# A change to a kernel

A Trainium2 kernel in raw Bass. Each change is traced through the code before it is run; then its result is given, and at the end why.

## The inputs

From the reference program:

~~~python
kernel_name = 'mk_sandwich_d1_jaxref_r4_856e08'
~~~

The reference program's inputs, by name, type and shape:

~~~text
L0_attn_hidden_states: float32 [4, 1024, 512]
L0_attn_W_in: float32 [512, 2048]
L0_attn_b_in: float32 [2048]
L0_attn_conv_w: float32 [4, 1024]
L0_attn_conv_b: float32 [1024]
L0_attn_W_x: float32 [1024, 160]
L0_attn_W_dt: float32 [128, 1024]
L0_attn_b_dt: float32 [1024]
L0_attn_W_out: float32 [1024, 512]
L0_attn_b_out: float32 [512]
L0_attn_a_log: float32 [1024, 16]
L0_attn_d_param: float32 [1024]
L0_ffn_SU_ug: float32 [512]
L0_ffn_SU_dp: float32 [2048]
L0_ffn_Wscale_ug: float32 [4096]
L0_ffn_Wscale_dp: float32 [512]
L0_ffn_W_up: float32 [2048, 512]
L0_ffn_W_gate: float32 [2048, 512]
L0_ffn_W_down: float32 [512, 2048]
~~~

## The kernel

This version passes the check below. Parts that the changes do not touch are left out, as marked.

~~~python
import concourse.bass as bass
from concourse import mybir
from contextlib import ExitStack
F32 = mybir.dt.float32
F32R = mybir.dt.float32r
ALU = mybir.AluOpType
ACT = mybir.ActivationFunctionType
P = 128
DM, DI, NST, DTR, KC = 512, 1024, 16, 128, 4
FF = 2048
BATCH, SEQ = 4, 1024
TOK = BATCH * SEQ
EPS = 1e-5
BIG = 3.0e38
T = 256
TB = T // P
NCH = TOK // T
CPB = SEQ // T
KT = DM // P
DT = DI // P
HALO = KC - 1
def wait_first(eng, sem, value, passed):
# ... lines 23 to 194 stand in the diff
            return ctx.enter_context(nc.sbuf_tensor(name, shape, dt))
        def pb(name, shape):
# ... lines 197 to 205 stand in the diff
        ident = sb("ident", [P, P])
        b_in = sb("b_in", [P, 2 * DT])
        b_conv = sb("b_conv", [P, DT])
        b_dt = sb("b_dt", [P, DT])
        d_skip = sb("d_skip", [P, DT])
        b_out = sb("b_out", [P, DM])
# ... lines 212 to 221 stand in the diff
        xnT = [sb(f"xnT{i}", [P, KT, T]) for i in range(2)]
        hid = sb("hid", [P, DT, HALO + T])
# ... lines 224 to 230 stand in the diff
        bc = sb("bc", [TB * 2 * NST, P])
        bcT = [sb(f"bcT{i}", [P, TB, 2 * NST]) for i in range(2)]
        NBG = 2
# ... lines 234 to 250 stand in the diff
        pM = pb("pM", [P, 2, T])
        pF = pb("pF", [P, 2, T])
        pD = [pb(f"pD{i}", [P, DM]) for i in range(TB)]
# ... lines 254 to 263 left out
        tap_done = sem("tap_done"); tap_added = sem("tap_added"); conv_done = sem("conv_done"); gate_done = sem("gate_done")
# ... lines 265 to 268 left out
        prod_done = sem("prod_done"); dbx_done = sem("dbx_done"); half_done = sem("half_done"); scan_done = sem("scan_done")
        carry_done = sem("carry_done"); h_turned = sem("h_turned"); acc_done = sem("acc_done")
        x_turned = sem("x_turned"); xT_evac = sem("xT_evac"); fx_turned = sem("fx_turned"); fx_hi = sem("fx_hi"); fx_lo = sem("fx_lo")
# ... lines 272 to 278 stand in the diff
        SPARE = (NCH - 2) * HT
# ... lines 280 to 283 left out
        M_SEQ = [(kind, 0, i) for kind, i in M_AFTER_FRONT + M_DELTA]
        T_SEQ = [("x", 0, 0)]
        PIECES = [("hid", 0, dt) for dt in range(DT)]
        for c in range(LAST + 1):
            cur, front, back, ff = chunk(c), chunk(c + 1), chunk(c - 1), chunk(c - 2)
# ... lines 289 to 310 left out
        M_NO = {use: i for i, use in enumerate(M_SEQ)}
# ... lines 312 to 340 left out
        DVE_OUT = {12: 0, 16: 1}
# ... lines 342 to 347 stand in the diff
            for c in range(LAST + 1):
                for k in range(SLOTS):
# ... lines 350 to 353 left out
        def _(sp):
            def load_pieces(kind, j, pair):
                no = PIECE_NO[kind, j, 2 * pair]
                if no >= RING:
                    old = PIECES[no - RING]
                    wait_first(sp, m_filled, M_NO[old[0], old[1], old[2] // 2] + 1, sp_passed)
                for a in range(2):
                    unit = 2 * pair + a + (DT if kind == "gate" else 0)
                    sp.dma_start(w_in[(no + a) % RING][:, :, :], W["W_in"][unit, :, :, :]).then_inc(w_piece[(no + a) % RING], 16)
            def load_x(j):
                if j:
                    wait_first(sp, x_turned, j, sp_passed)
                sp.dma_start(xb[:, :, :], rows_of(x, j)).then_inc(x_in, 16)
            def load_ug(j, ft):
# ... lines 368 to 378 stand in the diff
                for tb in range(TB):
                    sp.dma_start(scratch_bc[j:j + 1, :, tb * P:(tb + 1) * P].rearrange("a n t -> (a n) t"),
                                 bc[2 * NST * tb:2 * NST * (tb + 1), :]).then_inc(bc_stored, 16)
            def b_rows(j, g):
                if g < 2:
                    wait_first(sp, bc_stored, 16 * TB * (j + 1), sp_passed)
                if NG * j + g >= 2:
                    wait_first(sp, dbx_done, j * NST + NBG * (g - 1), sp_passed)
                sp.dma_start(bb[g % 2][:, :, :],
                             scratch_bc[j:j + 1, NBG * g:NBG * (g + 1), :].broadcast_to([P, NBG, T])).then_inc(bb_in[g % 2], 16)
# ... lines 389 to 414 stand in the diff
            def slot(c, k, cur, front, back, ff, fold):
# ... lines 416 to 429 left out
                if front is not None:
                    if k == 25:
                        store_bc(front)
                    if k == 27:
# ... lines 434 to 439 stand in the diff
                    load_res(back)
# ... lines 441 to 454 left out
        def _(pe):
# ... lines 456 to 527 left out
            def turn_rows(j):
                begin_m(("turn", j, 0))
                pe.transpose(pM[0:TB * 2 * NST, 1, 0:P], bcT[j % 2][:, :, :].rearrange("p a n -> p (a n)"), ident[:, :])
                for tb in range(TB):
                    mm = pe.transpose(pM[:, 0, tb * P:(tb + 1) * P], dt_rows[:, tb, :], ident[:, :])
                mm.then_inc(m_filled, 1)
            def dt_proj(j, pair):
                begin_m(("dt", j, pair))
                for a in range(2):
                    dt = 2 * pair + a
                    mm = pe.matmul(pM[:, a, :], w_dt[:, dt * P:(dt + 1) * P], dtin[:, :], start=True, stop=True)
                mm.then_inc(m_filled, 1)
            def out_proj(j, steps):
                for i in steps:
                    tb, dt = divmod(i, DT)
                    if dt == 0:
# ... lines 544 to 549 stand in the diff
                        mm.then_inc(m_filled, 1)
            PASSES = ((0, 0), (0, 1), (1, 0))
            def up_gate(j, ft):
                no = j * HT + ft
                pe.wait_ge(ug_in[no % 2], 16 * (no // 2 + 1))
                if ft == 0:
# ... lines 556 to 561 stand in the diff
                    for kt in range(KT):
                        for i, (a, b) in enumerate(PASSES):
                            mm = pe.matmul(gate_up_bank(no)[:, which, :], wug[no % 2][:, 2 * which + a, kt, :], fxT[b][:, kt, :],
                                           start=(kt == 0 and i == 0), stop=(kt == KT - 1 and i == len(PASSES) - 1))
                mm.then_inc(ug_mm, 1)
            def down(j, ft):
# ... lines 568 to 572 left out
                split = (prod_hi[no % 2], prod_lo[no % 2])
                for tb in range(TB):
                    for i, (a, b) in enumerate(PASSES):
# ... lines 576 to 582 stand in the diff
                        turn_x(front)
                    if fold is not None:
# ... lines 585 to 635 left out
            def front0():
                pe.wait_ge(loaded, 16 * NLOAD)
# ... lines 638 to 648 stand in the diff
            def full(use):
                act.wait_ge(m_filled, M_NO[use] + 1)
            def normalise(w, dst, src, j, done):
                act.wait_ge(shift_done[w], j + 1)
                for tb in range(TB):
                    act.activation(dst[:, tb, :], src[:, tb, :], ACT.Identity, scale=rstd[w][:, tb:tb + 1],
                                   bias=shift[w][:, tb:tb + 1]).then_inc(done, 1)
            def xT(j):
                act.wait_ge(x_turned, j + 1)
# ... lines 658 to 665 stand in the diff
                    act.activation(fxT[0][:, 2 * i:2 * i + 2, :].rearrange("p k t -> p (k t)"), hT[:, i * DM:(i + 1) * DM],
                                   ACT.Copy).then_inc(fx_hi, 1)
# ... lines 668 to 675 left out
            def conv_taps(j, dt):
                if dt == 0 and j >= 2:
                    act.wait_ge(y_gated, j - 1)
                act.wait_ge(m_evac, M_NO["hid", j, dt // 2] + 1)
                if DT * j + dt >= 2:
                    act.wait_ge(tap_added, HALO * (DT * j + dt - 1))
                act.activation(conv[j % 2][:, dt, :], hid[:, dt, HALO:], ACT.Identity, scale=taps[:, dt, HALO:HALO + 1],
                               bias=b_conv[:, dt:dt + 1])
                for k in range(HALO):
                    e = act.activation(tap[dt % 2][:, k, :], hid[:, dt, k:k + T], ACT.Copy, scale=taps[:, dt, k:k + 1])
                e.then_inc(tap_done, 1)
# ... lines 687 to 711 left out
            def exps(c, n, quarters):
                for q in quarters:
# ... lines 714 to 719 left out
                    for i in range(DQ):
                        dt = DQ * q + i
                        e = act.activation(da[q % 2][:, i, 1:], delta[c % 2][:, dt, 1:], ACT.Exp, scale=a_neg[:, dt, n:n + 1])
                    e.then_inc(da_done, 1)
# ... lines 724 to 729 stand in the diff
                    e = act.activation(gate[:, dt, :], pM[:, a, :], ACT.Identity, bias=b_in[:, DT + dt:DT + dt + 1])
                e.then_inc(m_evac, 1)
# ... lines 732 to 740 left out
            def high(j, ft):
                no = j * HT + ft
                act.wait_ge(p_done, no + 1)
                if no >= 2:
                    act.wait_ge(down_mm, no - 1)
                act.activation(prod_hi[no % 2][:, :], prod[no % 2][:, :], ACT.Copy).then_inc(p_hi, 1)
# ... lines 747 to 752 left out
            def slot(c, k, cur, front, back, ff, fold):
                n, s = divmod(k, 2)
                if k == 0 and front is not None:
# ... lines 756 to 775 stand in the diff
                    down_evac(fold)
                if k == 10 and fold is not None:
# ... lines 778 to 808 left out
            def front0():
                act.wait_ge(loaded, 16 * NLOAD)
                act.activation(a_neg[:, :, :], a_neg[:, :, :], ACT.Exp).then_inc(setup_a, 1)
                normalise("x", xb, xb, 0, xn_done)
# ... lines 813 to 821 stand in the diff
                    dt_proj(0, pair)
# ... lines 823 to 828 left out
        def _(dve):
# ... lines 830 to 841 left out
            def z_stats(j):
                dve.wait_ge(z_evac, TB * (j + 1))
# ... lines 844 to 850 stand in the diff
                dve.tensor_tensor(ob[:, tb, :], pM[:, :, :].rearrange("p a t -> p (a t)"), b_out[:, :], ALU.add).then_inc(m_evac, 1)
            def o_stats(j, tb):
                dve.wait_ge(m_evac, M_NO["out", j, tb] + 1)
                dve.bn_stats(stats["o"][:, tb, :], ob[:, tb, :]).then_inc(stats_done["o"], 1)
                wait_first(dve, stats_done["o"], TB * j + tb + 1, dve_passed)
# ... lines 856 to 861 stand in the diff
                        dve.wait_ge(dbx_done, NST * c + 1)
# ... lines 863 to 869 left out
                tiles = slice(q * DQ, (q + 1) * DQ)
                row = lambda t: t.rearrange("p d t -> p (d t)")
                dve.wait_ge(da_done, NQ * (NST * c + n) + q + 1)
                dve.tensor_tensor_scan(row(h[n % 2][:, tiles, :]), row(da[q % 2][:, :, :]), row(dbx[n % 2][:, tiles, :]), 0.0,
                                       ALU.mult, ALU.add).then_inc(scan_done, 1)
            def add_h(c, n, tb):
# ... lines 876 to 881 stand in the diff
                    dve.wait_ge(acc_done, i - TB + 1)
                    dve.scalar_tensor_tensor(acc[c % 2][:, tb, :], hT[:, :], cn, acc[c % 2][:, tb, :],
# ... lines 884 to 890 left out
            def f_low(j):
                for i in range(2):
                    dve.wait_ge(fx_hi, 2 * j + i + 1)
                    part = lambda t: t[:, 2 * i:2 * i + 2, :].rearrange("p k t -> p (k t)")
                    dve.tensor_tensor(part(fxT[1]), hT[:, i * DM:(i + 1) * DM], part(fxT[0]).bitcast(F32),
                                      ALU.subtract).then_inc(fx_lo, 1)
            def silu_up(j, ft):
# ... lines 898 to 901 left out
# ... lines 902 to 908 stand in the diff
                if k == 1:
                    if ff is not None:
# ... lines 911 to 935 left out
            def front0():
# ... lines 937 to 940 left out
                dve.wait_ge(loaded, 16 * NLOAD)
# ... lines 942 to 948 stand in the diff
            def moments(w, j):
                wait_first(pool, mv_done[w], TB * (j + 1), pool_passed)
                pool.tensor_scalar(veps[w][:, :], mv[w][:, :, 1], EPS, 1.0, ALU.add, ALU.mult).then_inc(veps_done[w], 1)
                pool.wait_ge(veps_done[w], j + 1)
                pool.tensor_tensor(rstd[w][:, :], veps[w][:, :], half[:, :], ALU.pow).then_inc(rstd_done[w], 1)
                pool.wait_ge(rstd_done[w], j + 1)
                pool.tensor_tensor(mrs[w][:, :], mv[w][:, :, 0], rstd[w][:, :], ALU.mult).then_inc(mrs_done[w], 1)
                wait_first(pool, mrs_done[w], j + 1, pool_passed)
                pool.tensor_scalar(shift[w][:, :], mrs[w][:, :], -1.0, 0.0, ALU.mult, ALU.add).then_inc(shift_done[w], 1)
            def make_u(c, i):
                tiles = slice(i * DT // 2, (i + 1) * DT // 2)
# ... lines 960 to 1024 left out
            def gating(j):
                pool.wait_ge(y_skip, DT * (j + 1))
# ... lines 1027 to 1033 stand in the diff
                        pool.wait_ge(tap_added, no)
                    pool.tensor_tensor(conv[j % 2][:, dt, :], conv[j % 2][:, dt, :], tap[dt % 2][:, k, :], ALU.add).then_inc(tap_added, 1)
# ... lines 1036 to 1091 left out
            def front0():
                pool.memset(hid[:, :, 0:HALO], 0.0).then_inc(halo_done, 1)
                pool.memset(half[:, :], -0.5).then_inc(setup_p, 1)
# ... lines 1095 to 1104 stand in the diff
_INS = ['L0_attn_hidden_states', 'L0_attn_W_in', 'L0_attn_b_in', 'L0_attn_conv_w', 'L0_attn_conv_b', 'L0_attn_W_x',
# ... lines 1106 to 1108 left out
def kernel(**inputs):
# ... lines 1110 to 1113 left out
    arrays, W = {}, {}
    def give(name, a):
        a = np.ascontiguousarray(a)
        arrays[f"in_{name}"] = a
        W[name] = nc.dram_tensor(f"in_{name}", a.shape, mybir.dt.from_np(a.dtype), kind="ExternalInput").ap()
# ... lines 1119 to 1134 left out
    h = np.ones((1, 1), np.float32)
# ... lines 1136 to 1148 stand in the diff
~~~

## The check

Each version is built for the chip and then run in the instruction-level simulator with its race detector on. The run must end, and the outputs must be finite and agree with the reference within bounds. A version can fail by a data race, a semaphore race, a deadlock, NaN or inf, wrong values, a read of memory that it has not written, or a refusal by the build. The simulator fills memory that was never written with NaN and refuses most reads of bytes that still belong to an earlier tile.

## Change 1, to the kernel above

~~~diff
--- before.py
+++ after.py
@@ -23,172 +23,24 @@
     eng.wait_ge(sem, value)
     eng.sem_inc(passed, 1)
 HT = FF // P
-def hadamard_block(nc, W, scratch_ug, scratch_wd):
-    ctx = ExitStack()
-    with ctx:
-        def sb(name, shape, dt=F32):
-            return ctx.enter_context(nc.sbuf_tensor(name, shape, dt))
-        def sem(name):
-            return ctx.enter_context(nc.semaphore(name))
-        TILES = 16
-        JOBS = (("up", (4, 8)), ("gate", (4, 8)), ("down", (1, 2, 4, 8)))
-        buf = [sb(f"had{i}", [P, TILES, DM]) for i in range(4)]
-        GROUP = 4
-        NS = 3
-        NG = len(JOBS) * TILES // GROUP
-        hi = [sb(f"split_hi{i}", [P, GROUP, DM], F32R) for i in range(NS)]
-        lo = [sb(f"split_lo{i}", [P, GROUP, DM], F32R) for i in range(NS)]
-        full = [sb(f"full{i}", [P, DM]) for i in range(2)]
-        h128 = sb("h128", [P, P])
-        su_ug = sb("su_ug", [P, KT])
-        su_dp = sb("su_dp", [P, HT])
-        scale_ug = sb("scale_ug", [P, 2 * HT])
-        gate_up = sb("gate_up", [P, HT])
-        row_scale = sb("row_scale", [P, HT])
-        wscale = sb("wscale", [P, DM])
-        ps = [ctx.enter_context(nc.psum_tensor(f"had_ps{i}", [P, DM], F32)) for i in range(4)]
-        w_in = [sem(f"hw_in{i}") for i in range(len(JOBS))]
-        small_in = sem("small_in")
-        su_done = sem("su_done"); rows_done = sem("rows_done")
-        plus_done = sem("plus_done"); minus_done = sem("minus_done")
-        mm_done = sem("mm_done")
-        full_done = sem("full_done"); hi_done = sem("hi_done"); lo_done = sem("lo_done")
-        stored = [sem(f"had_stored{i}") for i in range(NS)]
-        plan = []
-        for j, (name, strides) in enumerate(JOBS):
-            chain = [j]
-            for s in range(len(strides)):
-                chain.append(3 if s % 2 == 0 else j)
-            plan.append(chain)
-        before = [sum(len(s) for _, s in JOBS[:j]) for j in range(len(JOBS) + 1)]
-        CUT = 3
-        block = ctx.enter_context(nc.Block())
-        def tile_of(i):
-            j, r = divmod(i, TILES)
-            return (j, r // KT + r % KT * KT) if j < 2 else (j, r)
-        def split_out(t, i):
-            j = i // TILES
-            g = t[i // GROUP % NS]
-            if j < 2:
-                return g[:, :, :].rearrange("p a (k m) -> p k a m", k=KT)[:, i % GROUP, :, :]
-            return g[:, i % GROUP, :]
-        def as_tiles(v, j):
-            return v.rearrange("p (a m) -> p a m", a=4) if j < 2 else v
-        def wait_buffer(eng, i):
-            g = i // GROUP
-            if i % GROUP == 0 and g >= NS:
-                eng.wait_ge(stored[g % NS], 32 * (g // NS))
-        def halves(t, stride):
-            v = t[:, :, :].rearrange("p (g two s) m -> p g two (s m)", two=2, s=stride)
-            return v[:, :, 0, :], v[:, :, 1, :]
-        @block.sync
-        def _(sp):
-            for dst, src in ((h128[:, :], W["h128"]), (su_ug[:, :], W["SU_ug"]), (su_dp[:, :], W["SU_dp"]),
-                             (scale_ug[:, :], W["Wscale_ug"]),
-                             (wscale[:, :], W["Wscale_dp"].rearrange("(a n) -> a n", a=1).broadcast_to([P, DM]))):
-                sp.dma_start(dst, src).then_inc(small_in, 16)
-            for j, name in enumerate(("W_up", "W_gate")):
-                sp.dma_start(buf[j][:, :, :].rearrange("p (k q) m -> p k (q m)", k=KT),
-                             W[name].rearrange("(k p) f -> p k f", p=P)).then_inc(w_in[j], 16)
-            sp.dma_start(buf[2][:, :, :], W["W_down"].rearrange("(k p) m -> p k m", p=P)).then_inc(w_in[2], 16)
-            for g in range(NG):
-                j, q = divmod(g, TILES // GROUP)
-                for s, (t, done) in enumerate(((hi, hi_done), (lo, lo_done))):
-                    sp.wait_ge(done, GROUP * (g + 1))
-                    if j < 2:
-                        dst = scratch_ug[GROUP * q:GROUP * (q + 1), :, 2 * j + s, :].rearrange("a p m -> p a m")
-                    else:
-                        dst = scratch_wd[GROUP * q:GROUP * (q + 1), :, s, :].rearrange("a p m -> p a m")
-                    sp.dma_start(dst, t[g % NS][:, :, :].bitcast(F32)).then_inc(stored[g % NS], 16)
-            for i in range(NS):
-                sp.wait_ge(stored[i], 32 * NG // NS)
-        def butterflies(eng, j, s, mine):
-            stride = JOBS[j][1][s]
-            src, dst = buf[plan[j][s]], buf[plan[j][s + 1]]
-            if s == 0:
-                eng.wait_ge(w_in[j], 16)
-            done = before[j] + s
-            if done:
-                eng.wait_ge(plus_done, done)
-                eng.wait_ge(minus_done, done)
-            (s0, s1), (d0, d1) = halves(src, stride), halves(dst, stride)
-            cut = stride * DM * CUT // 8
-            if mine == "plus":
-                eng.tensor_tensor(d0, s0, s1, ALU.add)
-                eng.tensor_tensor(d1[:, :, 0:cut], s0[:, :, 0:cut], s1[:, :, 0:cut], ALU.subtract).then_inc(plus_done, 1)
-            else:
-                eng.tensor_tensor(d1[:, :, cut:], s0[:, :, cut:], s1[:, :, cut:], ALU.subtract).then_inc(minus_done, 1)
-        @block.vector
-        def _(dve):
-            dve.wait_ge(small_in, 80)
-            dve.tensor_scalar(su_ug[:, :], su_ug[:, :], float(DM) ** -0.5, None, ALU.mult).then_inc(su_done, 1)
-            dve.tensor_scalar(su_dp[:, :], su_dp[:, :], 0.5 * float(FF) ** -0.5, None, ALU.mult).then_inc(su_done, 1)
-            dve.tensor_tensor(gate_up[:, :], scale_ug[:, 0:HT], scale_ug[:, HT:], ALU.mult).then_inc(su_done, 1)
-            dve.wait_ge(su_done, 3)
-            dve.tensor_tensor(row_scale[:, :], su_dp[:, :], gate_up[:, :], ALU.mult).then_inc(rows_done, 1)
-            def lows(j, tiles):
-                for r in tiles:
-                    i = j * TILES + r
-                    dve.wait_ge(hi_done, i + 1)
-                    dve.scalar_tensor_tensor(split_out(lo, i), as_tiles(ps[i % 4][:, :], j), su_ug[:, r % KT:r % KT + 1],
-                                             split_out(hi, i).bitcast(F32), ALU.mult, ALU.subtract).then_inc(lo_done, 1)
-            butterflies(dve, 0, 0, "plus")
-            butterflies(dve, 0, 1, "plus")
-            butterflies(dve, 1, 0, "plus")
-            butterflies(dve, 1, 1, "plus")
-            lows(0, range(TILES))
-            butterflies(dve, 2, 0, "plus")
-            lows(1, range(0, 8))
-            butterflies(dve, 2, 1, "plus")
-            lows(1, range(8, 16))
-            butterflies(dve, 2, 2, "plus")
-            butterflies(dve, 2, 3, "plus")
-            dve.wait_ge(rows_done, 1)
-            for t in range(TILES):
-                i = 2 * TILES + t
-                dve.wait_ge(mm_done, i + 1)
-                if t >= 2:
-                    dve.wait_ge(lo_done, i - 1)
-                dve.scalar_tensor_tensor(full[t % 2][:, :], ps[i % 4][:, :], row_scale[:, t:t + 1], wscale[:, :],
-                                         ALU.mult, ALU.mult).then_inc(full_done, 1)
-                if t:
-                    dve.wait_ge(hi_done, i)
-                    dve.tensor_tensor(split_out(lo, i - 1), full[(t - 1) % 2][:, :], split_out(hi, i - 1).bitcast(F32),
-                                      ALU.subtract).then_inc(lo_done, 1)
-            i = 3 * TILES - 1
-            dve.wait_ge(hi_done, i + 1)
-            dve.tensor_tensor(split_out(lo, i), full[(TILES - 1) % 2][:, :], split_out(hi, i).bitcast(F32),
-                              ALU.subtract).then_inc(lo_done, 1)
-        @block.gpsimd
-        def _(pool):
-            for j in range(len(JOBS)):
-                for s in range(len(JOBS[j][1])):
-                    butterflies(pool, j, s, "minus")
-        @block.tensor
-        def _(pe):
-            pe.wait_ge(small_in, 80)
-            for i in range(len(JOBS) * TILES):
-                j, t = tile_of(i)
-                if i % TILES == 0:
-                    pe.wait_ge(plus_done, before[j + 1])
-                    pe.wait_ge(minus_done, before[j + 1])
-                if i >= 4:
-                    pe.wait_ge(*((lo_done, i - 3) if i - 4 < 2 * TILES else (full_done, i - 3 - 2 * TILES)))
-                pe.matmul(ps[i % 4][:, :], h128[:, :], buf[plan[j][-1]][:, t, :], start=True, stop=True).then_inc(mm_done, 1)
-        @block.scalar
-        def _(act):
-            act.wait_ge(su_done, 2)
-            for i in range(len(JOBS) * TILES):
-                j, t = tile_of(i)
-                wait_buffer(act, i)
-                if j < 2:
-                    act.wait_ge(mm_done, i + 1)
-                    act.activation(split_out(hi, i), as_tiles(ps[i % 4][:, :], j), ACT.Copy,
-                                   scale=su_ug[:, i % KT:i % KT + 1]).then_inc(hi_done, 1)
-                else:
-                    act.wait_ge(full_done, i - 2 * TILES + 1)
-                    act.activation(split_out(hi, i), full[i % 2][:, :], ACT.Copy).then_inc(hi_done, 1)
 def fused_block(nc, x, W, scratch_bc, scratch_ug, scratch_wd, out):
+    TILES = 16
+    with ExitStack() as once:
+        def first(name, shape, dt=F32):
+            return once.enter_context(nc.sbuf_tensor(name, shape, dt))
+        down = first("had_down", [P, TILES, DM])
+        had_in0 = first("had_in0", [P, KT, DM])
+        wscale = first("had_wscale", [P, 1, DM])
+        first("had_gap", [P, P * 2])
+        split = {"y_lo": first("had_y_lo", [P, KT, DM], F32R), "y_hi": first("had_y_hi", [P, KT, DM], F32R),
+                 "x_hi": first("had_x_hi", [P, KT, DM], F32R), "x_lo": first("had_x_lo", [P, KT, DM], F32R)}
+        pong = first("had_pong", [P, TILES, DM])
+    with ExitStack() as once:
+        split["r_hi"] = first("had_r_hi", [P, KT, DM], F32R)
+        split["r_lo"] = first("had_r_lo", [P, KT, DM], F32R)
+        had_in1 = first("had_in1", [P, KT, DM])
+        had_in2 = first("had_in2", [P, KT, DM])
+    had_in = (had_in0, had_in1, had_in2)
     ctx = ExitStack()
     with ctx:
         def sb(name, shape, dt=F32):
@@ -197,9 +49,22 @@
             return ctx.enter_context(nc.psum_tensor(name, shape, F32))
         def sem(name):
             return ctx.enter_context(nc.semaphore(name))
+        wug = [sb(f"wug{i}", [P, 4, KT, P], F32R) for i in range(2)]
+        wd = [sb(f"wd{i}", [P, 2, DM], F32R) for i in range(2)]
+        fxT = [sb(f"fxT_{s}", [P, KT, T], F32R) for s in ("hi", "lo")]
+        fo = sb("fo", [P, TB, DM])
+        th = sb("th", [P, T])
+        prod = [sb(f"prod{i}", [P, T]) for i in range(2)]
+        prod_hi = [sb(f"prod_hi{i}", [P, T], F32R) for i in range(2)]
+        prod_lo = [sb(f"prod_lo{i}", [P, T], F32R) for i in range(2)]
+        xr = [sb(f"xr{i}", [P, TB, DM]) for i in range(2)]
+        acc = {1: sb("acc1", [P, TB, DI])}
+        w_out = sb("w_out", [P, DT, DM])
+        h = [sb(f"h{i}", [P, DT, T]) for i in range(2)]
+        acc[0] = sb("acc0", [P, TB, DI])
+        gate = sb("gate", [P, DT, T])
         w_x = sb("w_x", [P, DT, DTR + 2 * NST])
         w_dt = sb("w_dt", [P, DI])
-        w_out = sb("w_out", [P, DT, DM])
         RING = 4
         w_in = [sb(f"w_in{i}", [P, KT, P]) for i in range(RING)]
         taps = sb("taps", [P, DT, KC])
@@ -212,10 +77,13 @@
         a_neg = sb("a_neg", [P, DT, NST])
         half = sb("half", [P, TB])
         half_gate = sb("half_gate", [P, 2 * HT])
+        h128 = [sb(f"h128_{s}", [P, P]) for s in ("plus", "minus")]
+        su_ug = sb("su_ug", [P, KT])
+        su_dp = sb("su_dp", [P, HT])
+        gate_up = sb("gate_up", [P, HT])
+        row_scale = sb("row_scale", [P, HT])
         xb = sb("xb", [P, TB, DM])
-        xr = [sb(f"xr{i}", [P, TB, DM]) for i in range(2)]
         ob = sb("ob", [P, TB, DM])
-        fo = sb("fo", [P, TB, DM])
         NORMS = ("x", "o", "f", "z")
         stats, mv, veps, rstd, mrs, shift = ({w: sb(f"{name}_{w}", [P, TB] + ([k] if k else [])) for w in NORMS}
                                              for name, k in (("stats", 6), ("mv", 2), ("veps", 0), ("rstd", 0), ("mrs", 0), ("shift", 0)))
@@ -224,7 +92,6 @@
         tap = [sb(f"tap{i}", [P, HALO, T]) for i in range(2)]
         conv = [sb(f"conv{i}", [P, DT, T]) for i in range(2)]
         delta = [sb(f"delta{i}", [P, DT, T]) for i in range(2)]
-        gate = sb("gate", [P, DT, T])
         u = sb("u", [P, DT, T])
         dt_rows = sb("dt_rows", [P, TB, DTR])
         dtin = sb("dtin", [P, T])
@@ -234,17 +101,8 @@
         NG = NST // NBG
         bb = [sb(f"bb{i}", [P, NBG, T]) for i in range(2)]
         dbx = [sb(f"dbx{i}", [P, DT, T]) for i in range(2)]
-        h = [sb(f"h{i}", [P, DT, T]) for i in range(2)]
         carry = sb("carry", [P, NST, DT])
         da0 = sb("da0", [P, NST, DT])
-        acc = [sb(f"acc{i}", [P, TB, DI]) for i in range(2)]
-        fxT = [sb(f"fxT_{s}", [P, KT, T], F32R) for s in ("hi", "lo")]
-        wug = [sb(f"wug{i}", [P, 4, KT, P], F32R) for i in range(2)]
-        wd = [sb(f"wd{i}", [P, 2, DM], F32R) for i in range(2)]
-        th = sb("th", [P, T])
-        prod = [sb(f"prod{i}", [P, T]) for i in range(2)]
-        prod_hi = [sb(f"prod_hi{i}", [P, T], F32R) for i in range(2)]
-        prod_lo = [sb(f"prod_lo{i}", [P, T], F32R) for i in range(2)]
         NQ, DQ = 4, DT // 4
         hT = pb("hT", [P, DI])
         da = [pb(f"decay{i}", [P, DQ, T]) for i in range(2)]
@@ -272,7 +130,12 @@
         y_turned = sem("y_turned"); y_skip = sem("y_skip"); y_gated = sem("y_gated"); out_mm = sem("out_mm")
         ug_mm = sem("ug_mm"); tanh_done = sem("tanh_done"); silu_done = sem("silu_done"); p_done = sem("p_done")
         p_hi = sem("p_hi"); p_lo = sem("p_lo"); down_mm = sem("down_mm")
-        NLOAD, NLATE = 8, 3
+        NLOAD, NLATE = 11, 3
+        w_out_in = sem("w_out_in"); down_in = [sem("down_in0"), sem("down_in1")]; wscale_in = sem("wscale_in")
+        had_loaded = [sem(f"had_loaded{i}") for i in range(len(had_in))]
+        had_setup = sem("had_setup"); first_tap = sem("first_tap"); turned_dve = sem("turned_dve"); turned_pool = sem("turned_pool")
+        had_mm = sem("had_mm"); had_hi = sem("had_hi"); had_lo = sem("had_lo")
+        had_stored = {name: sem(f"had_stored_{name}") for name in split}
         sp_passed, dve_passed, pool_passed = (sem(f"{e}_passed") for e in ("sp", "dve", "pool"))
         SLOTS = 2 * NST
         LAST = NCH + 2
@@ -342,6 +205,62 @@
         ACT_GATE = {18: 0, 20: 1, 30: 2}
         ACT_DT = {25: 0, 26: 1, 27: 2, 28: 3}
         POOL_ADDS = {5: (0,), 6: (1, 2), 7: (3, 4), 8: (5, 6), 9: (7,)}
+        GROUPS = [("up", 0)] + [("down", q) for q in range(KT)] + [("up", q) for q in range(1, KT)] + [("gate", q) for q in range(KT)]
+        NTILE = KT * len(GROUPS)
+        UG_GROUPS = [g for g, (name, q) in enumerate(GROUPS) if name != "down"]
+        SETS = ["x" if g % 2 == 0 else "y" for g in range(8)] + ["r"] * (len(GROUPS) - 8)
+        had_bank = [t[:, :, :].rearrange("p a t -> p (a t)") for t in (pF,)] + [t[:, :] for t in pD]
+        def split_use(g):
+            return SETS[:g].count(SETS[g])
+        IN_BUF = dict(zip(UG_GROUPS, (0, 0, 1, 2, 0, 1, 2, 0)))
+        def in_use(g):
+            return [IN_BUF[i] for i in UG_GROUPS if i < g].count(IN_BUF[g])
+        def next_in(g):
+            return [i for i in UG_GROUPS if i > g and IN_BUF[i] == IN_BUF[g]][:1]
+        def split_row(s, o):
+            g, r = divmod(o, KT)
+            t = split[f"{SETS[g]}_{s}"]
+            return t[:, r, :].rearrange("p (a m) -> p a m", a=KT) if GROUPS[g][0] == "down" else t[:, :, :].rearrange("p a (k m) -> p k a m", k=KT)[:, r, :, :]
+        def bank_tiles(o):
+            return had_bank[o % len(had_bank)].rearrange("p (a m) -> p a m", a=KT)
+        def had_scale(o):
+            g, r = divmod(o, KT)
+            return row_scale[:, KT * GROUPS[g][1] + r:KT * GROUPS[g][1] + r + 1] if GROUPS[g][0] == "down" else su_ug[:, r:r + 1]
+        HAD_PE, HAD_EVAC, HAD_STORE, HAD_LOAD = ({(c, k): [] for c in range(2) for k in range(SLOTS)} for i in range(4))
+        steps_of = lambda o: 1 if GROUPS[o // KT][0] == "down" else KT
+        HAD_EVAC[0, 0] += [2]
+        HAD_EVAC[0, 1] += [3]
+        HAD_STORE[0, 2] += [0]
+        HAD_LOAD[0, 1] += UG_GROUPS[1:2]
+        todo = [(o, i) for o in range(KT, NTILE) for i in range(steps_of(o))]
+        for c in range(2):
+            for k in range(SLOTS):
+                room = (1 + k % 2 if k < 11 else 4 if k < 16 else 2) if c == 0 else 2
+                while room and todo:
+                    o, i = todo.pop(0)
+                    HAD_PE[c, k].append((o, i))
+                    room -= 1
+                    if i == steps_of(o) - 1:
+                        at = divmod(SLOTS * c + k + 1, SLOTS)
+                        HAD_EVAC[at].append(o)
+                        if o % KT == KT - 1:
+                            HAD_STORE[divmod(SLOTS * c + k + 2, SLOTS)].append(o // KT)
+                            HAD_LOAD[at] += UG_GROUPS[2:4] if o // KT == KT else next_in(o // KT) if o // KT in UG_GROUPS else []
+        DVE_COLS = 352
+        def scale_down(eng, i, cols, done):
+            tiles = slice(TILES // 2 * i, TILES // 2 * (i + 1))
+            eng.wait_ge(down_in[i], 16)
+            eng.wait_ge(wscale_in, 16)
+            eng.tensor_tensor(down[:, tiles, cols], down[:, tiles, cols],
+                              wscale[:, :, cols].broadcast_to([P, TILES // 2, cols.stop - cols.start]), ALU.mult).then_inc(done, 1)
+        def butterfly(eng, i, stride, cols, done, count):
+            tiles = slice(0, TILES) if i is None else slice(TILES // 2 * i, TILES // 2 * (i + 1))
+            src, dst = (down, pong) if stride in (1, 4) else (pong, down)
+            (s0, s1), (d0, d1) = ([t[:, tiles, cols].rearrange("p (g two s) m -> p g two s m", two=2, s=stride)[:, :, a, :, :] for a in range(2)]
+                                  for t in (src, dst))
+            eng.wait_ge(done, count)
+            eng.tensor_tensor(d0, s0, s1, ALU.add).then_inc(done, 1)
+            eng.tensor_tensor(d1, s0, s1, ALU.subtract).then_inc(done, 1)
         block = ctx.enter_context(nc.Block())
         def run(front0, slot):
             front0()
@@ -368,11 +287,16 @@
                 no = j * HT + ft
                 if no >= 2:
                     wait_first(sp, ug_mm, no - 1, sp_passed)
+                if no == 0:
+                    for part in ("r_hi", "r_lo"):
+                        wait_first(sp, had_stored[part], 16 * SETS.count("r"), sp_passed)
                 sp.dma_start(wug[no % 2][:, :, :, :].bitcast(F32), scratch_ug[ft, :, :, :].rearrange("p s (k m) -> p s k m", k=KT)).then_inc(ug_in[no % 2], 16)
             def load_wd(j, ft):
                 no = j * HT + ft
                 if no >= 2:
                     wait_first(sp, down_mm, no - 1, sp_passed)
+                if no == 0:
+                    wait_first(sp, had_mm, NTILE, sp_passed)
                 sp.dma_start(wd[no % 2][:, :, :].bitcast(F32), scratch_wd[ft, :, :, :]).then_inc(wd_in[no % 2], 16)
             def store_bc(j):
                 wait_first(sp, m_evac, M_NO["turn", j, 0] + 1, sp_passed)
@@ -389,26 +313,56 @@
             def load_res(j):
                 if j >= 2:
                     wait_first(sp, out_stored[j % 2], 16 * (j // 2), sp_passed)
+                if j == 0:
+                    wait_first(sp, had_stored["y_lo"], 16 * SETS.count("y"), sp_passed)
                 sp.dma_start(xr[j % 2][:, :, :], rows_of(x, j)).then_inc(res_in[j % 2], 16)
             def store_out(j):
                 wait_first(sp, z_added, j + 1, sp_passed)
                 sp.dma_start(rows_of(out, j), xr[j % 2][:, :, :]).then_inc(out_stored[j % 2], 16)
+            def load_had(g):
+                name, q = GROUPS[g]
+                older = [i for i in UG_GROUPS if i < g and IN_BUF[i] == IN_BUF[g]]
+                if older or IN_BUF[g]:
+                    wait_first(sp, had_mm, KT * ((older[-1] if older else KT) + 1), sp_passed)
+                sp.dma_start(had_in[IN_BUF[g]][:, :, :], W[f"W_{name}"].rearrange("(k p) f -> p k f", p=P)[:, :, DM * q:DM * (q + 1)]
+                             ).then_inc(had_loaded[IN_BUF[g]], 16)
+            def store_had(g):
+                name, q = GROUPS[g]
+                for s, (part, done) in enumerate((("hi", had_hi), ("lo", had_lo))):
+                    wait_first(sp, done, KT * (g + 1), sp_passed)
+                    place = f"{SETS[g]}_{part}"
+                    if name == "down":
+                        dst = scratch_wd[KT * q:KT * (q + 1), :, s, :]
+                    else:
+                        dst = scratch_ug[KT * q:KT * (q + 1), :, 2 * (name == "gate") + s, :]
+                    sp.dma_start(dst.rearrange("a p m -> p a m"), split[place][:, :, :].bitcast(F32)).then_inc(had_stored[place], 16)
+            def load_down(i):
+                tiles = slice(TILES // 2 * i, TILES // 2 * (i + 1))
+                sp.dma_start(down[:, tiles, :], W["W_down"].rearrange("(k p) m -> p k m", p=P)[:, tiles, :]).then_inc(down_in[i], 16)
+            def load_out():
+                for part in ("x_hi", "x_lo"):
+                    wait_first(sp, had_stored[part], 16 * SETS.count("x"), sp_passed)
+                sp.dma_start(w_out[:, :, :], W["W_out"].rearrange("(k p) n -> p k n", p=P)).then_inc(w_out_in, 16)
             def front0():
                 load_x(0)
                 for dst, src in ((ident[:, :], W["ident"]), (taps[:, :, :], W["conv_w"]), (b_in[:, :], W["b_in"]),
                                  (b_conv[:, :], W["conv_b"]), (b_dt[:, :], W["b_dt"]), (d_skip[:, :], W["d_param"]),
-                                 (a_neg[:, :, :], W["a_log"]), (half_gate[:, :], W["Wscale_ug"])):
+                                 (a_neg[:, :, :], W["a_log"]), (half_gate[:, :], W["Wscale_ug"]),
+                                 (h128[0][:, :], W["h128"]), (su_ug[:, :], W["SU_ug"]), (su_dp[:, :], W["SU_dp"])):
                     sp.dma_start(dst, src).then_inc(loaded, 16)
                 load_pieces("hid", 0, 0)
                 load_pieces("hid", 0, 1)
+                sp.dma_start(wscale[:, :, :], W["Wscale_dp"].rearrange("(a b n) -> a b n", a=1, b=1).broadcast_to([P, 1, DM])).then_inc(wscale_in, 16)
+                load_down(0)
                 for dst, src in ((w_x[:, :, :], W["W_x"].rearrange("(k p) n -> p k n", p=P)), (w_dt[:, :], W["W_dt"]),
                                  (b_out[:, :], W["b_out"].rearrange("(a n) -> a n", a=1).broadcast_to([P, DM]))):
                     sp.dma_start(dst, src).then_inc(loaded_late, 16)
+                load_pieces("hid", 0, 2)
                 load_x(1)
-                load_pieces("hid", 0, 2)
+                load_down(1)
                 load_pieces("hid", 0, 3)
+                load_had(0)
                 load_pieces("hid", 1, 0)
-                sp.dma_start(w_out[:, :, :], W["W_out"].rearrange("(k p) n -> p k n", p=P)).then_inc(loaded_late, 16)
                 store_bc(0)
                 b_rows(0, 0)
                 b_rows(0, 1)
@@ -434,6 +388,12 @@
                         b_rows(front, 0)
                     if k == 30:
                         b_rows(front, 1)
+                for g in HAD_STORE.get((c, k), ()):
+                    store_had(g)
+                for g in HAD_LOAD.get((c, k), ()):
+                    load_had(g)
+                if c == 0 and k == 28:
+                    load_out()
                 if k == 18 and fold is not None:
                     store_out(fold)
                 if k == 20 and back is not None:
@@ -544,6 +504,8 @@
                         begin_m(("out", j, tb))
                     if i == 0:
                         pe.wait_ge(y_gated, j + 1)
+                        if j == 0:
+                            pe.wait_ge(w_out_in, 16)
                     o = pM[:, :, :].rearrange("p a t -> p (a t)")
                     mm = pe.matmul(o, gate[:, dt, tb * P:(tb + 1) * P], w_out[:, dt, :], start=(dt == 0), stop=(dt == DT - 1))
                     if dt == DT - 1:
@@ -556,6 +518,8 @@
                     pe.wait_ge(fx_lo, 2 * (j + 1))
                 if no:
                     pe.wait_ge(p_done, bank_users(no))
+                else:
+                    pe.wait_ge(had_lo, NTILE)
                 if no == SPARE + 1:
                     pe.wait_ge(scan_done, NQ * NST * NCH)
                 for which in (1, 0):
@@ -576,7 +540,30 @@
                         mm = pe.matmul(pD[tb][:, :], split[a][:, tb * P:(tb + 1) * P], wd[no % 2][:, b, :],
                                        start=(ft == 0 and i == 0), stop=(ft == HT - 1 and i == len(PASSES) - 1))
                 mm.then_inc(down_mm, 1)
+            def had(o, i):
+                g, r = divmod(o, KT)
+                if i == 0:
+                    if o == 0:
+                        pe.wait_ge(had_setup, 5)
+                    if o == KT:
+                        pe.wait_ge(turned_dve, 16)
+                        pe.wait_ge(turned_pool, 16)
+                    if o >= len(had_bank):
+                        pe.wait_ge(had_lo, o - len(had_bank) + 1)
+                    if g in UG_GROUPS and r == 0:
+                        pe.wait_ge(had_loaded[IN_BUF[g]], 16 * (in_use(g) + 1))
+                if g in UG_GROUPS:
+                    src, last, minus = had_in[IN_BUF[g]][:, i, :], i == KT - 1, (r & i).bit_count() % 2
+                else:
+                    src, last, minus = down[:, KT * GROUPS[g][1] + r, :], True, 0
+                mm = pe.matmul(had_bank[o % len(had_bank)], h128[minus][:, :], src, start=(i == 0), stop=last)
+                if last:
+                    mm.then_inc(had_mm, 1)
             def slot(c, k, cur, front, back, ff, fold):
+                in_slot(c, k, cur, front, back, ff, fold)
+                for o, i in HAD_PE.get((c, k), ()):
+                    had(o, i)
+            def in_slot(c, k, cur, front, back, ff, fold):
                 n, tb = divmod(k, 2)
                 if k == 0:
                     if front is not None:
@@ -638,11 +625,17 @@
                 turn_x(0)
                 for pair in range(4):
                     in_proj("hid", 0, pair, range(2 * KT))
-                pe.wait_ge(loaded_late, 16 * (NLATE + 1))
+                for o in range(2):
+                    for i in range(KT):
+                        had(o, i)
+                pe.wait_ge(loaded_late, 16 * NLATE)
                 x_proj(0, range(TB * DT))
                 turn_rows(0)
                 for pair in range(4):
                     dt_proj(0, pair)
+                for o in range(2, KT):
+                    for i in range(KT):
+                        had(o, i)
             run(front0, slot)
         @block.scalar
         def _(act):
@@ -658,8 +651,18 @@
                 if j >= 2:
                     act.wait_ge(m_filled, M_NO["gate", j - 2, 3] + 1)
                 act.activation(xnT[j % 2][:, :, :].rearrange("p k t -> p (k t)"), hT[:, :], ACT.Copy).then_inc(xT_evac, 1)
+            def had_high(o):
+                g, r = divmod(o, KT)
+                act.wait_ge(had_mm, o + 1)
+                if o == 0:
+                    act.wait_ge(had_setup, 5)
+                if r == 0 and split_use(g):
+                    act.wait_ge(had_stored[f"{SETS[g]}_hi"], 16 * split_use(g))
+                act.activation(split_row("hi", o), bank_tiles(o), ACT.Copy, scale=had_scale(o)).then_inc(had_hi, 1)
             def f_hi(j):
                 act.wait_ge(fx_turned, j + 1)
+                if j == 0:
+                    act.wait_ge(had_mm, NTILE)
                 if j:
                     act.wait_ge(ug_mm, HT * j)
                 for i in range(2):
@@ -724,6 +727,9 @@
             def gates(j, pair):
                 if pair == 0 and j:
                     act.wait_ge(m_evac, M_NO["out", j - 1, 1] + 1)
+                if pair == 0 and j == 0:
+                    act.wait_ge(turned_dve, 16)
+                    act.wait_ge(turned_pool, 16)
                 full(("gate", j, pair))
                 for a in range(2):
                     dt = 2 * pair + a
@@ -756,20 +762,22 @@
                     xT(front)
                 if cur is not None:
                     exps(cur, n, (2 * s, 2 * s + 1))
+                for o in HAD_EVAC.get((c, k), ()):
+                    had_high(o)
                 if k == 0:
                     if back is not None:
                         gates(back, 3)
+                if k == 1:
                     if fold is not None:
                         high(fold, HT - 2)
-                if k == 1:
                     if ff is not None:
                         f_hi(ff)
                     if fold is not None:
                         tanh(fold, HT - 1)
-                if k == 2 and fold is not None:
+                if k == 3 and fold is not None:
                     high(fold, HT - 1)
-                if k >= 4 and k % 2 == 0 and ff is not None:
-                    high(ff, (k - 4) // 2)
+                if k >= 5 and k % 2 and ff is not None:
+                    high(ff, (k - 5) // 2)
                 if front is not None and k in ACT_HID:
                     hidden(front, ACT_HID[k])
                 if k == 6 and fold is not None:
@@ -813,9 +821,9 @@
                 xT(0)
                 for pair in range(4):
                     hidden(0, pair)
-                    for dt in (2 * pair, 2 * pair + 1):
-                        conv_taps(0, dt)
                 conv_silu(0)
+                for o in range(2):
+                    had_high(o)
                 x_proj(0)
                 turn_rows(0)
                 for pair in range(4):
@@ -844,7 +852,7 @@
                 norm_stats("z", fo, j)
             def out_evac(j, tb):
                 if tb == 0:
-                    dve.wait_ge(loaded_late, 16 * (NLATE + 1))
+                    dve.wait_ge(loaded_late, 16 * NLATE)
                     if j:
                         dve.wait_ge(fx_turned, j)
                 dve.wait_ge(m_filled, M_NO["out", j, tb] + 1)
@@ -856,6 +864,9 @@
                 dve.bn_aggr(mv["o"][:, tb, :], stats["o"][:, tb, :]).then_inc(mv_done["o"], 1)
             def scan(c, n, q):
                 if n == 0:
+                    if q == 0 and c == 0:
+                        dve.wait_ge(turned_dve, 16)
+                        dve.wait_ge(turned_pool, 16)
                     if q == 0:
                         dve.wait_ge(half_done, c + 1)
                     if q == 2:
@@ -876,6 +887,8 @@
                 i = NST * TB * c + TB * n + tb
                 cn = bcT[c % 2][:, tb, NST + n:NST + n + 1]
                 dve.wait_ge(h_turned, i + 1)
+                if c == 1 and n == 0 and tb == 0:
+                    dve.wait_ge(had_stored["y_hi"], 16 * SETS.count("y"))
                 if n == 0:
                     dve.tensor_scalar(acc[c % 2][:, tb, :], hT[:, :], cn, None, ALU.mult).then_inc(acc_done, 1)
                 else:
@@ -902,7 +915,34 @@
                 dve.scalar_tensor_tensor(prod[no % 2][:, :], th[:, :], 1.0, gate_up_bank(no)[:, 1, :], ALU.add, ALU.mult).then_inc(silu_done, 1)
                 dve.wait_ge(silu_done, no + 1)
                 dve.tensor_tensor(prod[no % 2][:, :], gate_up_bank(no)[:, 0, :], prod[no % 2][:, :], ALU.mult).then_inc(p_done, 1)
+            def had_low(o):
+                g, r = divmod(o, KT)
+                dve.wait_ge(had_hi, o + 1)
+                if r == 0 and split_use(g):
+                    dve.wait_ge(had_stored[f"{SETS[g]}_lo"], 16 * split_use(g))
+                dve.scalar_tensor_tensor(split_row("lo", o), bank_tiles(o), had_scale(o), split_row("hi", o).bitcast(F32),
+                                         ALU.mult, ALU.subtract).then_inc(had_lo, 1)
+            def conv_first(pair):
+                dve.wait_ge(m_evac, M_NO["hid", 0, pair] + 1)
+                if pair == 0:
+                    dve.wait_ge(halo_done, 1)
+                tiles = (2 * pair, 2 * pair + 1)
+                for dt in tiles:
+                    dve.tensor_scalar(conv[0][:, dt, :], hid[:, dt, HALO:], taps[:, dt, HALO:HALO + 1], b_conv[:, dt:dt + 1],
+                                      ALU.mult, ALU.add).then_inc(first_tap, 1)
+                for k in range(HALO):
+                    for a, dt in enumerate(tiles):
+                        if k:
+                            dve.wait_ge(tap_added, 2 * HALO * pair + 2 * (k - 1) + a + 1)
+                        else:
+                            dve.wait_ge(first_tap, dt + 1)
+                        dve.scalar_tensor_tensor(conv[0][:, dt, :], hid[:, dt, k:k + T], taps[:, dt, k:k + 1], conv[0][:, dt, :],
+                                                 ALU.mult, ALU.add).then_inc(tap_added, 1)
             def slot(c, k, cur, front, back, ff, fold):
+                in_slot(c, k, cur, front, back, ff, fold)
+                for o in HAD_EVAC.get((c, k), ()):
+                    had_low(o)
+            def in_slot(c, k, cur, front, back, ff, fold):
                 n, tb = divmod(k, 2)
                 if cur is not None:
                     scan(cur, n, 2 * tb)
@@ -942,7 +982,30 @@
                 dve.tensor_scalar(half_gate[:, :], half_gate[:, :], 0.5, None, ALU.mult).then_inc(setup_d, 1)
                 dve.wait_ge(setup_a, 1)
                 dve.tensor_scalar(a_neg[:, :, :], a_neg[:, :, :], -1.0, None, ALU.mult).then_inc(setup_d, 1)
+                dve.tensor_scalar(h128[1][:, :], h128[0][:, :], -1.0, None, ALU.mult).then_inc(had_setup, 1)
+                dve.tensor_scalar(su_ug[:, :], su_ug[:, :], float(DM) ** -0.5, None, ALU.mult).then_inc(had_setup, 1)
+                dve.tensor_scalar(su_dp[:, :], su_dp[:, :], 2.0 * float(FF) ** -0.5, None, ALU.mult).then_inc(had_setup, 1)
+                dve.wait_ge(setup_d, 2)
+                dve.tensor_tensor(gate_up[:, :], half_gate[:, 0:HT], half_gate[:, HT:], ALU.mult).then_inc(had_setup, 1)
+                dve.wait_ge(had_setup, 4)
+                dve.tensor_tensor(row_scale[:, :], su_dp[:, :], gate_up[:, :], ALU.mult).then_inc(had_setup, 1)
+                mine = slice(0, DVE_COLS)
+                scale_down(dve, 0, mine, turned_dve)
+                conv_first(0)
+                butterfly(dve, 0, 1, mine, turned_dve, 1)
+                conv_first(1)
+                butterfly(dve, 0, 2, mine, turned_dve, 3)
                 x_stats(1)
+                conv_first(2)
+                butterfly(dve, 0, 4, mine, turned_dve, 5)
+                conv_first(3)
+                scale_down(dve, 1, mine, turned_dve)
+                for i, stride in enumerate((1, 2, 4)):
+                    butterfly(dve, 1, stride, mine, turned_dve, 8 + 2 * i)
+                dve.wait_ge(had_setup, 5)
+                for o in range(2):
+                    had_low(o)
+                butterfly(dve, None, 8, mine, turned_dve, 14)
             run(front0, slot)
         @block.gpsimd
         def _(pool):
@@ -1027,7 +1090,7 @@
                 pool.wait_ge(gate_done, j + 1)
                 pool.tensor_tensor(gate[:, :, :], conv[j % 2][:, :, :], gate[:, :, :], ALU.mult).then_inc(y_gated, 1)
             def add_taps(j, dt):
-                pool.wait_ge(tap_done, DT * j + dt + 1)
+                pool.wait_ge(tap_done, DT * (j - 1) + dt + 1)
                 for k in range(HALO):
                     no = HALO * (DT * j + dt) + k
                     if k:
@@ -1095,10 +1158,16 @@
                 pool.memset(carry[:, :, :], 0.0).then_inc(setup_p, 1)
                 pool.wait_ge(setup_p, 2)
                 moments("x", 0)
-                for dt in range(DT):
-                    add_taps(0, dt)
+                theirs = slice(DVE_COLS, DM)
+                for i in range(2):
+                    scale_down(pool, i, theirs, turned_pool)
+                    for at, stride in enumerate((1, 2, 4)):
+                        butterfly(pool, i, stride, theirs, turned_pool, 7 * i + 1 + 2 * at)
+                    if i == 0:
+                        moments("x", 1)
+                butterfly(pool, None, 8, theirs, turned_pool, 14)
+                pool.wait_ge(tap_added, HALO * DT)
                 halo(1)
-                moments("x", 1)
                 decay0(0)
                 first_product(0, 0)
             run(front0, slot)
@@ -1136,13 +1205,11 @@
     while len(h) < P:
         h = np.block([[h, h], [h, -h]])
     give("h128", h)
-    give("ones", np.ones((1, P), np.float32))
     out = nc.dram_tensor("out", (TOK, DM), F32, kind="ExternalOutput").ap()
     scratch_bc = nc.dram_tensor("scratch_bc", (NCH, 2 * NST, T), F32, kind="Internal").ap()
     x = W["hidden_states"].rearrange("b l m -> (b l) m").rearrange("(c t) m -> c t m", t=T)
     scratch_ug = nc.dram_tensor("scratch_ug", (HT, P, 4, DM), F32, kind="Internal").ap()
     scratch_wd = nc.dram_tensor("scratch_wd", (HT, P, 2, DM), F32, kind="Internal").ap()
-    hadamard_block(nc, W, scratch_ug, scratch_wd)
     fused_block(nc, x, W, scratch_bc, scratch_ug, scratch_wd, out.rearrange("(c t) m -> c t m", t=T))
     r = run_bass_kernel_spmd(nc, [arrays], core_ids=[0])
     return r.results[0]["out"].reshape(BATCH, SEQ, DM)
~~~

### Trace

1. The hunks in order.
 - `hadamard_block` is removed. Overlay tensors are added: `down`, `had_in0..2`, `wscale`, the split sets x, y, r, and `pong`.
 - The main SBUF list is reordered so that its head covers those bytes. `h128` (2), `su_ug`, `su_dp`, `gate_up` and `row_scale` are new.
 - `NLOAD` goes to 11, new semaphores appear, and the tables `HAD_PE/EVAC/STORE/LOAD` are built with helpers.
 - SP gets `load_had`, `store_had`, `load_down`, `load_out`, and waits before `wug`, `wd`, `xr`.
 - PE gets `had`, writing `pF`, `pD0`, `pD1`. ACT gets `had_high`, later `high` slots and a wait in `gates`. DVE gets `had_low`, `conv_first` and butterflies. Pool loses chunk 0's taps and gets butterflies.
 - `ones` and the call of the old block go.

2. Overlay addresses, bytes per partition. First scope: `down` 0–32768, `had_in0` –40960, `wscale` –43008, gap –44032, `y_lo` –52224, `y_hi` –60416, `x_hi` –68608, `x_lo` –76800, `pong` –109568. Second scope: `r_hi` 0–8192, `r_lo` –16384, `had_in1` –24576, `had_in2` –32768. Main: `wug` 0–16384, `wd` –24576, `fxT` –32768, `fo`, `th`, `prod`, `prod_hi`, `prod_lo` –44032, `xr` –52224, `acc1` –60416, `w_out` –76800, `h` –93184, `acc0` –101376, `gate` –109568. Each overlay ends on a main boundary.

3. Space. The new small tensors add 1024+16+64+64+64 = 1232 bytes. The tail after `gate` is 5120+4096+8192+128+512+160+2048+512+136+1232+8192+384+8192+8288+6144+16384+16384+8192+1024+1024+512+512+4096+16384+1024 = 118872, so the end is 228440 and the passing version's was 227208. The passing code already exceeds 224−16 KiB = 212992, so its limit is another one, set in a left-out line. Against 229376, 936 bytes remain; rounding the small tensors to 32 bytes adds about 552. A narrow fit, and padding is not shown.

4. Schedule. `todo` holds 16 down steps, then 7 groups of 16. For c=0, k=0..10 the room is 1,2,1,... = 16, so group 4 ends at (0,10). Slots k=11..14 do group 5 and k=15..21 group 6. Slots k=22..29 do group 7. Group 8 covers (0,30)..(1,5), then groups 9, 10, 11 end at (1,13), (1,21), (1,29). The last store is (1,31), inside the tables.

5. Is a store behind an SP wait that needs it? `load_out` at (0,28) needs x stores 16*4: groups 0, 2, 4, 6, the last queued at (0,23). `load_res(0)` needs y_lo at 64: groups 1, 3, 5, 7, the last at (0,31), and back=0 begins at c=1. `load_ug(0,0)` needs four r stores, the last at (1,31), while ff=0 begins at c=2; prefetch slots are left out, so whether it is called earlier cannot be read. The same holds for `load_wd` and `had_mm` 48.

6. Input buffers. `IN_BUF` is 0:0, 5:0, 6:1, 7:2, 8:0, 9:1, 10:2, 11:0. Load 5 waits `had_mm` 4; loads 6 and 7 at (0,11) wait 20, so all reads of `down` are over before its tiles 8–15 are overwritten. Load 8 waits 24. PE's group 5 waits `16 * (in_use(g) + 1)` = 32. Closed.

7. PSUM rotation. `had_bank` has three banks. PE waits `had_lo` o−2 for o≥3, the count meaning tile o−3 is evacuated. ACT then DVE read in order through `had_hi`. Does this deadlock? o=3 in front0 needs `had_lo` 1, given by DVE's front0. At (0,1) o=6 needs tile 3, evacuated in ACT and DVE slot 1; PE's `in_slot` of that slot precedes `had`. At (0,3) tiles 8, 9 need 5, 6, evacuated in slot 2. Fine. Before the FF use, `pe.wait_ge(had_lo, NTILE)` protects the banks.

8. Split reuse. Group 2 (x) waits `had_stored` 16 for each part; that store is at (0,2), its first evacuation at (0,4). Group 9 (r) evacuates first at (1,8), with group 8's store at (1,7). One store per place is in flight, so the counts cannot be filled by another DMA. The r writes land on `down` tiles 0–7 after `had_mm` 33. Closed.

9. First writes over overlays. `h`: scan waits `turned_dve` 16 and `turned_pool` 16. `gate`: same waits at pair 0. `acc1`: `had_stored["y_hi"]` 64 in `add_h`. `fxT`: `act.wait_ge(had_mm, NTILE)`. `th` and `prod` follow ACT's wait through `tanh_done`. `wscale` is last read before the turned counts, far ahead of `prod_hi`. `w_out`: x stores and `w_out_in`. Closed.

10. Butterfly counts. One half gives 1+6 = 7; two give 14; stride 8 makes 16. DVE waits 1, 3, 5, then 8, 10, 12, 14; Pool's `7 * i + 1 + 2 * at` gives the same. Data goes down, pong, down, pong, down. The columns 0–352 and 352–512 are disjoint between engines, so no pair shares bytes. Patterns have three free dims g, s, m. The Trainium skill's DVE scalar-operand page calls the layout three 3-D patterns; with partitions carried apart, as its SBUF page says, that fits.

11. Arithmetic. `half_gate` carries 0.5 twice, so 0.25, times 2.0 gives the old 0.5. `wscale` acts on columns, and commutes with row transforms. For up/gate the four matmuls use the sign of `(r & i).bit_count()`, the 4-point Hadamard. The destination order (a, p, k m) matches `load_ug`.

12. Loads. `loaded` has 8+3 = 11 DMAs, `loaded_late` 3, and both visible `NLATE + 1` waits are changed. `had_setup` reaches 5, with `wait_ge(had_setup, 4)` before `row_scale`.

13. Conv of chunk 0. Each pair adds 6 to `tap_added`, with waits 6·pair+2(k−1)+a+1 matching the issue order, 24 in all. Pool waits 24 before `halo(1)` and before its own increments. `tap_done` now counts from chunk 1, matching `DT * (j - 1) + dt + 1`. ACT's chunk 1 waits 21, 24, 27 and so on up to 42, all reachable. Would `conv_silu(0)` wait per tile, with 3(dt+1)? Interleaving would then make it early; its lines are left out. Its call after all pairs suggests a total count.

14. Front deadlock? SP's `load_pieces("hid", 0, 2)` needs pair 0 filled, `load_x(1)` needs `x_turned` 1, then `load_down(1)`; PE fills pair 0 and raises `x_turned` 1 before it needs any of these loads. `load_had(0)` precedes PE's `had(0)`. ACT's `had_high(0)` follows `conv_silu(0)`, fed by DVE before its second half. No cycle.

15. `high` moves one slot: tile 14 at k=1, 15 at k=3, the rest at 5+2ft up to 13 at k=31. All 16 are issued in order, and the wait `down_mm` no−1 looks backwards. PE's `down` slot is left out, so its lag cannot be tested.

16. Weighing. No printed line shows a fault. The riskiest new access is the r split written over `down`, closed by PE order and `had_mm`. What remains is unseen: `conv_silu`'s wait, the prefetch and `down` slots, and the thin space margin. The forecast is a pass.

Verdict before the run: it passes the check (chance of passing: 77 in 100).

### Result

The version was refused by the build.

~~~text
AssertionError: ran out of SBUF while allocating tensor carry (dt.float32[128, 16, 8]); need 512B, have 224B (base=229120, top=229344)
  line 1213, in kernel: fused_block(nc, x, W, scratch_bc, scratch_ug, scratch_wd, out.rearrange("(c t) m -> c t m", t=T))
  line 104, in fused_block: carry = sb("carry", [P, NST, DT])
  line 47, in sb: return ctx.enter_context(nc.sbuf_tensor(name, shape, dt))
~~~

## Trying a fix

The build refuses `carry`: it needs 512 bytes at base 229120, and the top 229344 leaves 224. `da0` needs another 512, so the list ends 800 bytes over. The change's permanent `h128` pair, 2 × 512 bytes, sets this off; the other four small tensors are too small to cure it. Both matrices serve only the weight transform, and `had_gap`, 1024 bytes at 43008 to 44032, is reserved but unused then. Putting the pair there frees 1024 bytes and keeps every overlay boundary.

A second fault lies behind it: PE's `had` subscripts `down`, but in that block `def down(j, ft):` hides the tensor, so a function would be subscripted. A second name, `had_down`, reaches it there; `scale_down`, `butterfly` and `load_down` stand outside PE's block.

~~~diff
--- before.py
+++ after.py
@@ -29,8 +29,8 @@
         def first(name, shape, dt=F32):
             return once.enter_context(nc.sbuf_tensor(name, shape, dt))
-        down = first("had_down", [P, TILES, DM])
+        down = had_down = first("had_down", [P, TILES, DM])
         had_in0 = first("had_in0", [P, KT, DM])
         wscale = first("had_wscale", [P, 1, DM])
-        first("had_gap", [P, P * 2])
+        h128 = [first(f"had_h128_{s}", [P, P]) for s in ("plus", "minus")]
         split = {"y_lo": first("had_y_lo", [P, KT, DM], F32R), "y_hi": first("had_y_hi", [P, KT, DM], F32R),
                  "x_hi": first("had_x_hi", [P, KT, DM], F32R), "x_lo": first("had_x_lo", [P, KT, DM], F32R)}
@@ -78,5 +78,4 @@
         half = sb("half", [P, TB])
         half_gate = sb("half_gate", [P, 2 * HT])
-        h128 = [sb(f"h128_{s}", [P, P]) for s in ("plus", "minus")]
         su_ug = sb("su_ug", [P, KT])
         su_dp = sb("su_dp", [P, HT])
@@ -556,5 +555,5 @@
                     src, last, minus = had_in[IN_BUF[g]][:, i, :], i == KT - 1, (r & i).bit_count() % 2
                 else:
-                    src, last, minus = down[:, KT * GROUPS[g][1] + r, :], True, 0
+                    src, last, minus = had_down[:, KT * GROUPS[g][1] + r, :], True, 0
                 mm = pe.matmul(had_bank[o % len(had_bank)], h128[minus][:, :], src, start=(i == 0), stop=last)
                 if last:
~~~

`carry` now starts at 228096 and `da0` ends at 229120, 224 bytes below the top, and `had` reads the tensor. The new risk is `prod_lo[1]` over `h128[1]`: its write likely follows `p_hi` and so `ug_mm`, which PE raises only after its transform matmuls and `had_lo` 48. The refusal may still hide a fault in the schedule, such as SP's waits before `load_ug` or the wait in `conv_silu`, not fully printed. A pass is likelier than not. Chance of passing: 80 in 100.

The patched version passed the check.

The run confirms that the list now fits and that the patched version ends with right values in the simulator; it was not run on a chip. The patch cures both build faults and gives up no part of the change. No message reports the second fault, which is read from the printed code, and no run tested the `had_down` hunk alone; renaming PE's `down` function would have served too. By the printed sizes `prod_lo[1]` takes the whole 1024 bytes of the old gap, so it lies over both `h128` matrices, not over `h128[1]` alone. That `prod_lo[1]` is written after `p_hi` stays a guess at left-out lines, though the race detector raised nothing.

## Why change 1 failed

The rule that decides the case is the allocator's: each tensor, when it is allocated, must end at or below the top that the message prints. Before the change the list ended near 228896, if slots are 32 bytes, and so fitted with about 448 to spare. The change adds 1232 bytes unpadded, while the moved tensors keep their sizes.

The second fault rests on a rule of Python. A name read in a nested function resolves to the nearest enclosing scope that binds it, so inside PE's function `down` is the local `def`, and a function cannot be subscripted. Before the change no tensor of that name existed.

On a chip. The build refuses this version, so no program exists and nothing reaches a chip.

The trace in hindsight. Step 3 went wrong. Its list sums correctly to 228440, but it started the addresses at 0, took 229376 as the limit and closed on "A narrow fit, and padding is not shown." At `carry` its sum gives 227416, while the message says 229120: 1704 bytes more. Its rounding explains about 552; the rest is not explained by the printed tensors, so some reserve ahead of them is likely. The top is also 32 bytes lower than assumed. The printed code did show the growth in a list already within about 2 KiB of that limit, beside an unused gap of 1024 bytes.

No step compared names. Steps 6 and 10 followed the tensor `down`, and step 15 mentioned PE's `down` slot, yet none noticed that `def down(j, ft)` shares a scope with `had`. Both lines were printed, so step 16's "No printed line shows a fault" was false.

Step 2's "Each overlay ends on a main boundary" is also false by its own addresses: `x_hi` ends at 68608, inside `w_out` (60416 to 76800). That slip did no harm, since `load_out` waits for the stores of both `x_hi` and `x_lo`. The refusal left the ordering steps untested; the patched version then ran to its end with no deadlock or race, which agrees with step 14's "No cycle."

To carry over. When a change adds resident tensors to an SBUF list already near its limit, do not take a raw sum within about 2 KiB of it as a fit, since padding and reserved bytes come on top (1704 bytes at `carry` here). The repaired list, with a raw sum of 227416, still fitted, so count the growth against the spare that is really left. When a new tensor takes a short name, check each engine function that reads it for a nearer binding of the same name, be it a `def`, a parameter or an assignment.
